# A change to a kernel

A Trainium2 kernel in raw Bass. Each change is traced through the code before it is run; then its result is given, and at the end why.

## The inputs

From the reference program:

~~~python
kernel_name = 'mk_conv_preact_d2_conv_nhwc128_6751e1'
~~~

The reference program's inputs, by name, type and shape:

~~~text
x: float32 [1, 512, 512, 128]
L0_conv_Wa1: float32 [128, 16]
L0_conv_ba1: float32 [16]
L0_conv_Wa2: float32 [128, 16]
L0_conv_ba2: float32 [16]
L0_conv_Wb1: float32 [128, 16]
L0_conv_bb1: float32 [16]
L0_conv_Wb2: float32 [128, 16]
L0_conv_bb2: float32 [16]
L0_conv_ln2_g: float32 [16]
L0_conv_ln2_b: float32 [16]
L0_conv_Wg: float32 [128, 128]
L0_conv_bg: float32 [128]
L0_conv_Wz: float32 [16, 128]
L0_conv_bz: float32 [128]
L1_conv_mask: float32 [1, 512, 512]
L1_conv_ln1_w: float32 [128]
L1_conv_ln1_b: float32 [128]
L1_conv_pi_w: float32 [128, 128]
L1_conv_pi_b: float32 [128]
L1_conv_gi_w: float32 [128, 128]
L1_conv_gi_b: float32 [128]
L1_conv_ln2_w: float32 [64]
L1_conv_ln2_b: float32 [64]
L1_conv_po_w: float32 [128, 64]
L1_conv_po_b: float32 [128]
L1_conv_go_w: float32 [128, 64]
L1_conv_go_b: float32 [128]
~~~

## The kernel

This version passes the check below. Parts that the changes do not touch are left out, as marked.

~~~python
import concourse.bass as bass
from concourse import mybir
from contextlib import ExitStack
FP32 = mybir.dt.float32
BF16 = mybir.dt.bfloat16
FP16 = mybir.dt.float16
ALU = mybir.AluOpType
ACT = mybir.ActivationFunctionType
AX = mybir.AxisListType
P = 128
BANK = 512
GN_EPS = 1e-5
LN_EPS = 1e-5
class Scope:
    def __init__(self, nc, stack, tag):
        self.nc, self.stack, self.tag = nc, stack, tag
        self.handles = []
        stack.callback(self.clear)
    def sbuf(self, name, shape, dtype=FP32):
        return self.stack.enter_context(self.nc.sbuf_tensor(f"{self.tag}_{name}", shape, dtype))
    def psum(self, name, shape, dtype=FP32):
        return self.stack.enter_context(self.nc.psum_tensor(f"{self.tag}_{name}", shape, dtype))
    def sem(self, name):
        handle = self.nc.alloc_semaphore(name=f"{self.tag}_{name}")
        self.handles.append(handle)
        return handle
# ... lines 27 to 30 left out
    def sems(self, name, n):
        return [self.sem(f"{name}{i}") for i in range(n)]
def column(vector):
    return vector.rearrange("(p a) -> p a", a=1)
def prepare(nc, K, W, load_ahead):
    with ExitStack() as stack:
# ... lines 37 to 42 left out
        wide = s.sbuf("wide", [P, P])
# ... lines 44 to 50 left out
        loaded, built, turned, kept = s.sem("loaded"), s.sem("built"), s.sem("turned"), s.sem("kept")
        biased, centred, done = s.sem("biased"), s.sem("centred"), s.sem("done")
        rounded = s.sem("rounded")
        loads = [
# ... lines 55 to 63 left out
        ] + [(Wz[16 * k:16 * k + 16, :], W["Wz"]) for k in range(4)] + [
            (cols[16 * k:16 * k + 16, 9:10], column(W["ln2_g0"])) for k in range(4)] + [
            (K.bias4[32 * k + 16 * m:32 * k + 16 * m + 16, n:n + 1], column(W[name]))
            for k in range(4) for m, n, name in ((0, 0, "ba1"), (1, 0, "bb1"), (0, 1, "ba2"), (1, 1, "bb2"))]
# ... lines 68 to 77 stand in the diff
                def step(ins):
                    nonlocal n
                    ins.then_inc(built, 1)
                    n += 1
                    pool.wait_ge(built, n)
                def diagonal(tile, pattern, base=0, fill=1.0):
                    step(pool.affine_select(out=tile, in_=tile, compare_op=ALU.not_equal, fill=fill, base=base,
                                            pattern=pattern, channel_multiplier=1))
# ... lines 86 to 91 left out
                step(pool.affine_select(out=view, in_=view, compare_op=ALU.is_ge, fill=0.0, base=0,
# ... lines 93 to 101 stand in the diff
                step(pool.affine_select(out=K.halves[:, 64:128], in_=K.halves[:, 64:128], compare_op=ALU.is_ge,
                                        fill=0.0, base=-2, pattern=[[0, 64]], channel_multiplier=1))
                step(pool.memset(center16[:], -1.0 / 16))
                view = center16[:].rearrange("p (g c) -> p g c", c=16)
                step(pool.affine_select(out=view, in_=view, compare_op=ALU.is_ge, fill=0.0, base=0,
                                        pattern=[[-16, 4], [0, 16]], channel_multiplier=1))
# ... lines 108 to 114 stand in the diff
                pe.wait_ge(loaded, 16 * len(loads))
# ... lines 116 to 189 left out
def norm_from_moments(nc, s, block, K, moments, moments_ready):
    var, deviation = s.sbuf("gn_var", [P, 1]), s.sbuf("gn_dev", [P, 1])
    chain, var_ready, dev_ready = s.sem("gn_chain"), s.sem("gn_var_ready"), s.sem("gn_dev_ready")
    def vector_part(dve):
# ... lines 194 to 202 left out
        dve.reciprocal(K.gn_scale[:], deviation[:]).then_inc(chain, 1)
        dve.wait_ge(chain, 4)
        dve.scalar_tensor_tensor(K.gn_shift[:], K.gn_mean[:], -1.0, K.gn_scale[:], ALU.mult, ALU.mult).then_inc(chain, 1)
        dve.wait_ge(chain, 5)
    def scalar_part(act):
# ... lines 208 to 237 stand in the diff
            def _(sp):
                with sp.Fori(0, chunks // 2 - 1) as r:
                    for u in range(2):
# ... lines 241 to 246 stand in the diff
                    for u in range(2):
                        dve.wait_ge(loaded[u], r * 16 + 16)
                        for g in range(BY_DVE):
# ... lines 250 to 273 left out
            def _(pe):
                pe.wait_ge(wide_ready, 1)
                for m in range(2):
                    pe.matmul(moments[:, m:m + 1], wide[:, m, :, :].rearrange("p g c -> p (g c)"), K.mean_col[:],
                              start=True, stop=True).then_inc(moments_ready, 1)
            @block.scalar
            def _(act):
                def chunk(r, u):
                    act.wait_ge(loaded[u], r * 16 + 16)
                    if not isinstance(r, int) or r or u:
# ... lines 284 to 290 stand in the diff
                for u in range(2):
                    chunk(0, u)
                with act.Fori(1, chunks // 2) as r:
# ... lines 294 to 296 left out
def block_of(nc):
    def run(build):
# ... lines 299 to 338 stand in the diff
                    for k in range(GROUPS):
                        reload(r, k)
                    for half in range(2):
# ... lines 342 to 377 left out
                def step(r, g, end=None):
                    for h in range(2):
                        if end is None or g + 2 < end:
                            turn(r, g + 2, h)
                        if end is None or g + 1 < end:
                            product(r, g + 1, h)
# ... lines 384 to 394 left out
            def _(act):
                act.sem_inc(sig, 2)
                act.sem_inc(opened, 1)
                def round_high(r, g, h):
                    act.wait_ge(turned, r * PAIRS + (2 * g + h + 1))
                    if h == 0:
                        act.wait_ge(done, r * PAIRS + (2 * g + 2))
                    act.activation(high[:, g % GROUPS, 2 * h:2 * h + 2, :], x_ps[:, (2 * g + h) % SLOTS, :, 0:N], ACT.Copy,
                                   scale=K.gn_scale[:]).then_inc(rounded, 1)
# ... lines 404 to 413 left out
                def step(r, g, end=None):
                    sigmoid(r, g)
                    if end is None or g + 3 < end:
                        round_high(r, g + 3, 0)
                    if end is None or g + 2 < end:
                        open_first(r, g + 2)
                    if end is None or g + 3 < end:
                        round_high(r, g + 3, 1)
                for g in range(2):
                    for h in range(2):
                        round_high(0, g, h)
                act.wait_ge(folded, 2)
                open_first(0, 0)
# ... lines 427 to 432 stand in the diff
                for g in range(TAIL):
                    step(REPS - 1, g, TAIL)
            @block.vector
            def _(dve):
                dve.sem_inc(rest_ready, SLOTS)
# ... lines 438 to 442 left out
                def rest(r, g, h):
                    dve.wait_ge(rounded, r * PAIRS + (2 * g + h + 1))
                    dve.scalar_tensor_tensor(low[:, g % GROUPS, 2 * h:2 * h + 2, :], x_ps[:, (2 * g + h) % SLOTS, :, 0:N], K.gn_scale[:],
                                             high[:, g % GROUPS, 2 * h:2 * h + 2, :], ALU.mult, ALU.subtract).then_inc(rest_ready, 1)
                def multiply(r, g):
                    dve.wait_ge(done, r * PAIRS + (2 * g + 2 + 2 * GROUPS))
                    dve.wait_ge(opened, r * GROUPS + (g + 2))
                    dve.wait_ge(sig, r * GROUPS + (g + 1))
# ... lines 451 to 461 stand in the diff
                with dve.Fori(0, REPS - 1) as r:
# ... lines 463 to 466 left out
def stage3_triangle(nc, K, ab_d, z_d, N):
    RB, C, SLOTS = N // P, 16, 3
    UNITS, CHUNK = 2 * RB, C // 2
# ... lines 470 to 479 left out
        total, total2 = s.sbuf("total", [P, RB, N]), s.sbuf("total2", [P, RB, N])
        parts = ab[:].rearrange("p x m h k j -> p (x m h k) j").rearrange("p (x h c) j -> p x h c j", x=2, h=2)
        def square(c, n):
            return z[:, C - 1, 2 + n % 2, :] if c + 1 < C else raw[:, 2, n % 2, :]
        z_ps = s.psum("z_ps", [P, RB, BANK])
        t_ps = s.psum("t_ps", [P, 4, BANK])
        loaded, stored = s.sems("loaded", SLOTS), s.sems("stored", 2)
        turned, rounded, rest_ready, product, taken, squared, summed, summed2 = [
            s.sem(n) for n in ("turned", "rounded", "rest_ready", "product", "taken", "squared", "summed", "summed2")]
        zeroed, meant, scaled, var_ready, dev_ready, inverted, cleared, normed, z_rounded, z_split = [
            s.sem(n) for n in ("zeroed", "meant", "scaled", "var_ready", "dev_ready", "inverted", "cleared", "normed", "z_rounded", "z_split")]
# ... lines 491 to 604 left out
                def rest(c, v):
                    dve.wait_ge(rounded, UNITS * c + ORDER.index(v) + 1)
                    src = t_ps[:, v, 0:N] if v < RB else raw[:, (2 * c + 1) % SLOTS, v % RB, :]
                    dve.tensor_tensor(ab[:, c % 2, v // RB, 1, v % RB, :], src, ab[:, c % 2, v // RB, 0, v % RB, :],
                                      ALU.subtract).then_inc(rest_ready, 1)
# ... lines 610 to 622 left out
                def variance(ib):
                    dve.wait_ge(summed2, RB * (C - 2) + ib + 1)
                    dve.tensor_scalar(total2[:, ib, :], total2[:, ib, :], 1.0 / C, LN_EPS, ALU.mult, ALU.add).then_inc(scaled, 1)
                    dve.wait_ge(scaled, ib + 1)
                    dve.wait_ge(meant, ib + 1)
                    dve.tensor_tensor(total2[:, ib, :], total2[:, ib, :], raw[:, 0, ib, :], ALU.subtract).then_inc(var_ready, 1)
# ... lines 629 to 653 left out
def stage4_layer0(nc, K, x, z_d, x1_d, N):
    CB, ROWS, U = N // P, 16, 4
    GROUPS = ROWS // U
    x_v = x.rearrange("(i p q) c -> p i q c", q=CB, p=P)
    with ExitStack() as stack:
        s = Scope(nc, stack, "s4")
        xt = s.sbuf("xt", [P, GROUPS, U, CB, P])
# ... lines 661 to 665 left out
        stats = s.sbuf("stats", [P, N, 6])
        mv = s.sbuf("mv", [P, 2])
        pair = s.sbuf("pair", [P, 2])
        Wg = s.sbuf("Wg", [P, P])
        bg = s.sbuf("bg", [P, 1])
# ... lines 671 to 673 left out
        loaded, z_loaded, stored = s.sems("loaded", GROUPS), s.sems("z_loaded", GROUPS), s.sems("stored", GROUPS)
        turned, kept, g_prod, z_prod, sig, mixed, added, counted = [
            s.sem(n) for n in ("turned", "kept", "g_prod", "z_prod", "sig", "mixed", "added", "counted")]
        padded, folded, shifted, moments_ready, chain = s.sem("padded"), s.sem("folded"), s.sem("shifted"), s.sem("moments_ready"), s.sem("chain")
        @block_of(nc)
        def _(block):
# ... lines 680 to 783 left out
                def step(r, i, last=False):
                    if not (last and i + 2 >= ROWS):
                        mix(r, i + 2)
                    statistics(r, i)
# ... lines 788 to 803 left out
            def _(pool):
                pool.memset(zt[64:128, :, :, :], 0.0).then_inc(padded, 1)
                pool.sem_inc(added, 8)
                with pool.Fori(0, N // ROWS) as r:
                    for i in range(ROWS):
                        if i % U == 0:
                            pool.wait_ge(stored[i // U], r * 16 + 16)
                        pool.wait_ge(counted, r * ROWS + (i + 1))
                        pool.wait_ge(mixed, r * ROWS + (i + 3))
                        pool.tensor_tensor(x1T[:, i // U, i % U, :], gz[:, i % 4, :], xT[:, i % 8, :], ALU.add).then_inc(added, 1)
# ... lines 814 to 820 stand in the diff
        xt = s.sbuf("xt", [P, GROUPS, U, N])
# ... lines 822 to 842 stand in the diff
            s.sem(n) for n in ("spread", "scaled", "rounded", "rest_ready", "g_done", "p_done", "sig", "h_ready", "masked")]
        @block_of(nc)
        def _(block):
            @block.sync
            def _(sp):
                def load(r, k):
                    sp.dma_start(xt[:, k, :, :], x1_d[bass.ds(r * BODY + U * k, U)].rearrange("i p j -> p i j")).then_inc(loaded[k], 16)
# ... lines 850 to 853 left out
                def group(r, k, last=False):
                    sp.wait_ge(scaled, r * PAIRS + (2 * k + 2 + PAIRS))
                    if not last:
                        load(r + 1, k)
                    sp.wait_ge(masked, r * GROUPS + (k + 1))
# ... lines 859 to 865 stand in the diff
                sp.wait_ge(mask_turned, 1)
                sp.dma_start(mask_d, mask_p[:]).then_inc(mask_kept, 16)
# ... lines 868 to 881 stand in the diff
                act.sem_inc(sig, 1)
                def affine(r, k):
                    r, k = r + k // GROUPS, k % GROUPS
# ... lines 885 to 892 stand in the diff
                def round_high(r, n):
                    act.wait_ge(scaled, r * PAIRS + (n + 1 + PAIRS))
                    act.wait_ge(p_done, r * PAIRS + (n + 1))
                    act.activation(high[:, n % 4, :, :], xc[:, n % 4, :, :], ACT.Identity).then_inc(rounded, 1)
# ... lines 897 to 900 left out
                def step(r, n, last=False):
# ... lines 902 to 906 left out
                    if n % BLOCK == 5 and not (last and n + 3 >= PAIRS):
                        keep_rows(r, (n + 3) // BLOCK)
                    if n % 2 == 1 and not (last and n + 1 + LEAD >= PAIRS):
# ... lines 910 to 915 stand in the diff
                for k in range(5, LEAD // 2 + 1):
# ... lines 917 to 922 stand in the diff
                for n in range(PAIRS):
                    step(REPS - 1, n, last=True)
            @block.gpsimd
            def _(pool):
                def rest(r, n):
                    pool.wait_ge(rounded, r * PAIRS + (n + 1))
                    pool.tensor_tensor(low[:, n % 4, :, :], xc[:, n % 4, :, :], high[:, n % 4, :, :], ALU.subtract).then_inc(rest_ready, 1)
# ... lines 930 to 936 stand in the diff
                    if n % 2 == 1:
                        hide(r, n // 2)
                pool.sem_inc(rest_ready, 4)
# ... lines 940 to 946 stand in the diff
                    for n in range(PAIRS):
# ... lines 948 to 951 left out
            def _(dve):
# ... lines 953 to 990 stand in the diff
                    if n % BLOCK == 5 and chained:
                        invert(r, (n + 3) // BLOCK)
                    if not (last and n + 2 >= PAIRS):
                        scale(r, n + 2)
                    if n % BLOCK == 5 and chained:
                        split_high(r, (n + 3) // BLOCK)
# ... lines 997 to 1008 stand in the diff
                for n in range(BLOCK, LEAD - 1):
                    statistics(0, n)
                scale(0, 0)
# ... lines 1012 to 1018 left out
            def _(pe):
                pe.sem_inc(p_done, 4)
                def turn(r, n):
                    if n % 2 == 0:
                        pe.wait_ge(affined, r * GROUPS + (n // 2 + 1))
                    for row in range(2 * n, 2 * n + 2):
                        pe.wait_ge(counted, r * BODY + (row + 1))
                        for q in range(CB):
                            last = pe.transpose(x_ps[:, row % 2, q * P:(q + 1) * P],
                                                xt[:, row // U % GROUPS, row % U, q * P:(q + 1) * P], K.ident[:])
                        last.then_inc(turned, 1)
# ... lines 1030 to 1045 stand in the diff
                            done = pe.matmul(dst[:, j, 0:N], weights[:, w, :], part[:, n % 4, j, :], start=first, stop=last)
                    return done
                def project(r, n):
                    pe.wait_ge(rest_ready, r * PAIRS + (n + 5))
# ... lines 1050 to 1073 left out
                    step(REPS - 1, n, last=True)
def stage6_triangles(nc, K, h_d, mask_d, y_d, r_d, N):
# ... lines 1076 to 1082 stand in the diff
        s = Scope(nc, stack, "s6")
# ... lines 1084 to 1087 left out
        total, total2 = s.sbuf("total", [P, RB, N]), s.sbuf("total2", [P, RB, N])
        parts = s.sbuf("parts", [P, RB, 2, N], FP16)
        y_ps = s.psum("y_ps", [P, RB, BANK])
        t_ps = s.psum("t_ps", [P, 4, BANK])
        loaded, stored = s.sems("loaded", GROUP), s.sems("stored", GROUP)
        mask_loaded, hidden, turned, rounded, rest_ready = [
            s.sem(n) for n in ("mask_loaded", "hidden", "turned", "rounded", "rest_ready")]
        zeroed, product, copied, summed, squared, summed2, chain, scaled, var_ready, dev_ready, inverted, part_ready, parts_ready, parts_stored = [
            s.sem(n) for n in ("zeroed", "product", "copied", "summed", "squared", "summed2", "chain", "scaled", "var_ready", "dev_ready",
                               "inverted", "part_ready", "parts_ready", "parts_stored")]
        def number(t, r, u):
            return r * GROUP + (HALF * t + u)
        def units(t, r, u, v):
            return r * (GROUP * UNITS[t]) + (HALF * UNITS[0] * t + UNITS[t] * u + v)
# ... lines 1102 to 1113 left out
        def _(block):
            @block.sync
            def _(sp):
                def load(t, r, u):
                    first = r * GROUP + (2 * HALF * t + u)
                    sp.dma_start(at[:, u, :, :], h_v[bass.ds(first, 1)].rearrange("a m b j -> m (a b) j")).then_inc(loaded[u], 16)
                    sp.dma_start(bt[:, u, :, :], h_v[bass.ds(first + HALF, 1)].rearrange("a m b j -> m (a b) j")).then_inc(loaded[u], 16)
# ... lines 1121 to 1146 left out
                for u in range(GROUP):
                    sp.wait_ge(stored[u], D // GROUP * 16 + 16)
                sp.wait_ge(parts_stored, 16)
            @block.gpsimd
# ... lines 1151 to 1156 stand in the diff
                channels(pool, hide)
            @block.tensor
            def _(pe):
# ... lines 1160 to 1168 left out
                def channel(t, r, u):
                    after = following(t, r, u)
                    pe.wait_ge(rest_ready, units(t, r, u, UNITS[t]))
                    for ib in range(RB):
                        pe.wait_ge(summed2, number(t, r, u) * RB + (ib + 1))
                        terms = [(kb, a, b) for kb in range(RB) for a, b in ((0, 0), (0, 1), (1, 0))]
                        for m, (kb, a, b) in enumerate(terms):
                            last = pe.matmul(y_ps[:, ib, 0:N], ab[:, u % 2, 0, a, kb, ib * P:(ib + 1) * P],
# ... lines 1177 to 1183 stand in the diff
                channels(pe, channel)
            @block.scalar
            def _(act):
                def round_high(t, r, u, v):
# ... lines 1188 to 1190 left out
                    else:
                        m, half = v // 2, slice(v % 2 * 2, v % 2 * 2 + 2)
                        if v % 2 == 0:
                            act.wait_ge(hidden, number(t, r, u) * 2 + (m + 1))
                        act.activation(ab[:, u % 2, m, 0, half, :], (at, bt)[m][:, u, half, :], ACT.Copy).then_inc(rounded, 1)
                def square(n, ib):
                    act.wait_ge(summed, n)
                    act.activation(y_ps[:, ib, 0:N], y_ps[:, ib, 0:N], ACT.Square).then_inc(squared, 1)
# ... lines 1199 to 1214 stand in the diff
                for u in range(2):
                    act.wait_ge(stored[u], D // GROUP * 16 + 16)
# ... lines 1217 to 1226 left out
            def _(dve):
# ... lines 1228 to 1230 left out
                def rest(t, r, u, v):
# ... lines 1232 to 1235 left out
                    else:
                        m, half = v // 2, slice(v % 2 * 2, v % 2 * 2 + 2)
                        dve.tensor_tensor(ab[:, u % 2, m, 1, half, :], (at, bt)[m][:, u, half, :], ab[:, u % 2, m, 0, half, :],
                                          ALU.subtract).then_inc(rest_ready, 1)
                def add_square(n, ib):
                    dve.wait_ge(squared, n)
# ... lines 1242 to 1257 stand in the diff
                for ib in range(RB):
                    dve.wait_ge(summed2, RB * (D - 1) + (ib + 1 + RB))
                    dve.tensor_scalar(total2[:, ib, :], total2[:, ib, :], 1.0 / D, LN_EPS, ALU.mult, ALU.add).then_inc(scaled, 1)
# ... lines 1261 to 1271 left out
def stage7_layer1(nc, K, y_d, r_d, x1_d, out, N):
    CB, PAIRS, U = N // P, 8, 4
    GROUPS, REPS = 2 * PAIRS // U, N // (2 * PAIRS)
# ... lines 1275 to 1288 left out
        r_ps = s.psum("r_ps", [P, 2, BANK])
        p_ps = s.psum("p_ps", [P, 2, BANK])
        g_ps = s.psum("g_ps", [P, 2, BANK])
        o_ps = s.psum("o_ps", [P, 2, BANK])
        y_loaded, x_loaded, stored = s.sems("y_loaded", GROUPS), s.sems("x_loaded", GROUPS), s.sems("stored", GROUPS)
        spread, scaled, rounded, rest_ready, g_done, p_done, sig, mixed, added, turned, kept = [
            s.sem(n) for n in ("spread", "scaled", "rounded", "rest_ready", "g_done", "p_done", "sig", "mixed", "added", "turned", "kept")]
# ... lines 1296 to 1344 left out
                def step(r, n, last=False):
                    if not (last and n + 4 >= PAIRS):
                        spread_scale(r, n + 4)
                    if not (last and n + 2 >= PAIRS):
                        project(r, n + 2)
                    turn(r, n)
# ... lines 1351 to 1368 left out
                def rest(r, n):
                    dve.wait_ge(rounded, r * PAIRS + (n + 1))
                    dve.tensor_tensor(low[:, n % 4, :], yn[:, n % 4, :], high[:, n % 4, :], ALU.subtract).then_inc(rest_ready, 1)
# ... lines 1372 to 1377 left out
                def step(r, n, last=False):
                    if not (last and n + 4 >= PAIRS):
                        scale(r, n + 4)
                    if not (last and n + 2 >= PAIRS):
                        mix(r, n + 2)
                    if not (last and n + 4 >= PAIRS):
                        rest(r, n + 4)
# ... lines 1385 to 1400 left out
                def round_high(r, n):
                    act.wait_ge(scaled, r * PAIRS + (n + 3))
                    act.wait_ge(p_done, r * PAIRS + (n + 1))
                    act.activation(high[:, n % 4, :], yn[:, n % 4, :], ACT.Identity).then_inc(rounded, 1)
# ... lines 1405 to 1450 left out
def pair_layers(nc, x, W, out):
    N = x.shape[0]
    x_flat = x.rearrange("i j c -> (i j) c")
    out_flat = out.rearrange("i j c -> (i j) c")
    RB = N // P
    ab_d = nc.dram_tensor("ab_d", [N, 32, N], FP32, kind="Internal").ap()
    z_d = nc.dram_tensor("z_d", [32, N, N], FP16, kind="Internal").ap()
    x1_d = nc.dram_tensor("x1_d", [N, P, N], FP32, kind="Internal").ap()
    h_d = nc.dram_tensor("h_d", [N, P, N], FP32, kind="Internal").ap()
    mask_d = nc.dram_tensor("mask_d", [P, RB * N], FP32, kind="Internal").ap()
    y_d = nc.dram_tensor("y_d", [N, 64, N], FP32, kind="Internal").ap()
    r_d = nc.dram_tensor("r_d", [N, 2, N], FP16, kind="Internal").ap()
    with ExitStack() as stack:
        s = Scope(nc, stack, "k")
# ... lines 1465 to 1471 stand in the diff
        K.Wg, K.bg = s.sbuf("Wg", [P, P]), s.sbuf("bg", [P, 1])
        K.Wz, K.z_bias = s.sbuf("Wz", [P, P], FP16), s.sbuf("z_bias", [P, 1])
# ... lines 1474 to 1481 stand in the diff
        stage6_triangles(nc, K, h_d, mask_d, y_d, r_d, N)
# ... lines 1483 to 1492 left out
def kernel(**inputs):
# ... lines 1494 to 1498 left out
    def give(name, array):
        array = np.ascontiguousarray(array)
        arrays[f"in_{name}"] = array
        return nc.dram_tensor(f"in_{name}", array.shape, FP32, kind="ExternalInput").ap()
# ... lines 1503 to 1509 left out
~~~

## The check

Each version is built for the chip and then run in the instruction-level simulator with its race detector on. The run must end, and the outputs must be finite and agree with the reference within bounds. A version can fail by a data race, a semaphore race, a deadlock, NaN or inf, wrong values, a read of memory that it has not written, or a refusal by the build. The simulator fills memory that was never written with NaN and refuses most reads of bytes that still belong to an earlier tile.

## Change 1, to the kernel above

~~~diff
--- before.py
+++ after.py
@@ -68,10 +68,14 @@
         with nc.Block() as block:
             @block.sync
             def _(sp):
+                for dst, src in loads[0::2]:
+                    sp.dma_start(dst, src).then_inc(loaded, 16)
                 load_ahead(sp)
-                for dst, src in loads:
-                    sp.dma_start(dst, src).then_inc(loaded, 16)
                 sp.wait_ge(loaded, 16 * len(loads))
+            @block.scalar
+            def _(act):
+                for dst, src in loads[1::2]:
+                    act.dma_start(dst, src).then_inc(loaded, 16)
             @block.gpsimd
             def _(pool):
                 n = 0
@@ -93,9 +97,9 @@
                                         pattern=[[-4, 32], [0, 4]], channel_multiplier=1))
                 step(pool.affine_select(out=view, in_=view, compare_op=ALU.is_ge, fill=0.0, base=3,
                                         pattern=[[4, 32], [0, 4]], channel_multiplier=-1))
-                step(pool.memset(K.select64[:], 0.0))
-                for part in range(2):
-                    diagonal(K.select64[:], [[-1, 64]], base=-64 * part, fill=1.0 / 2048)
+                step(pool.memset(K.select32[:], 0.0))
+                for part in range(4):
+                    diagonal(K.select32[:], [[-1, 32]], base=-32 * part, fill=1.0 / 2048)
                 step(pool.memset(K.halves[:], 1.0 / 2048))
                 step(pool.affine_select(out=K.halves[:, 0:64], in_=K.halves[:, 0:64], compare_op=ALU.is_ge, fill=0.0,
                                         base=1, pattern=[[0, 64]], channel_multiplier=-1))
@@ -108,7 +112,7 @@
                 step(pool.affine_select(out=view, in_=view, compare_op=ALU.is_ge, fill=0.0, base=15,
                                         pattern=[[16, 4], [0, 16]], channel_multiplier=-1))
                 pool.memset(K.mean_col[:], 1.0 / P).then_inc(built, 1)
-            BUILT = 17
+            BUILT = 19
             @block.tensor
             def _(pe):
                 pe.wait_ge(built, BUILT)
@@ -208,30 +212,30 @@
         act.wait_ge(var_ready, 1)
         act.activation(deviation[:], var[:], ACT.Sqrt).then_inc(dev_ready, 1)
     return vector_part, scalar_part
-def stage1_statistics(nc, K, W, x, N):
-    T, BY_ACT = 128, 8
+def stage1_statistics(nc, K, W, x, N, ahead):
+    T, BY_ACT = 128, 6
     BY_DVE = 32 - BY_ACT
     chunks = N * N // P // T
     x_v = x.rearrange("(p n t) c -> n p t c", p=P, t=T)
     with ExitStack() as stack:
         s = Scope(nc, stack, "s1")
         xt = s.sbuf("xt", [P, 2, T, P])
-        stats = s.sbuf("stats", [P, BY_DVE, chunks, 6])
-        junk = s.sbuf("junk", [P, 2 * BY_ACT, T * 4])
-        sums, total = s.sbuf("sums", [P, 2, BY_ACT, chunks]), s.sbuf("total", [P, 2, BY_ACT])
-        mv = s.sbuf("mv", [P, BY_DVE, 2])
-        square = s.sbuf("square", [P, BY_DVE])
-        wide = s.sbuf("wide", [P, 2, 32, 4])
-        moments = s.psum("moments", [P, 2])
         loaded = s.sems("loaded", 2)
-        used, aggregated, wide_ready, moments_ready = s.sem("used"), s.sem("aggregated"), s.sem("wide_ready"), s.sem("moments_ready")
-        summed, reduced = s.sem("summed"), s.sem("reduced")
         def load(sp, r, u):
             sp.dma_start(xt[:, u, :, :], x_v[bass.ds(r * 2 + u, 1)].rearrange("a p t c -> p (a t) c")).then_inc(loaded[u], 16)
         def load_ahead(sp):
             for u in range(2):
                 load(sp, 0, u)
         prepare(nc, K, W, load_ahead)
+        stats = s.sbuf("stats", [P, BY_DVE, chunks, 6])
+        unused = s.sbuf("unused", [P, BY_ACT, T * 4], BF16), s.psum("unused_ps", [P, BY_ACT, T * 4])
+        sums, total = s.sbuf("sums", [P, 2, BY_ACT, chunks]), s.sbuf("total", [P, 2, BY_ACT])
+        mv = s.sbuf("mv", [P, BY_DVE, 2])
+        square = s.sbuf("square", [P, BY_DVE])
+        wide = s.sbuf("wide", [P, 2, 32, 4])
+        moments = s.psum("moments", [P, 2])
+        used, aggregated, wide_ready, moments_ready = s.sem("used"), s.sem("aggregated"), s.sem("wide_ready"), s.sem("moments_ready")
+        summed, reduced = s.sem("summed"), s.sem("reduced")
         with nc.Block() as block:
             norm_vector, norm_scalar = norm_from_moments(nc, s, block, K, moments, moments_ready)
             @block.sync
@@ -241,6 +245,8 @@
                         sp.wait_ge(used, r * 2 + (u + 1))
                         sp.wait_ge(summed, r * 2 + (u + 1))
                         load(sp, r + 1, u)
+                for k in range(ahead.GROUPS):
+                    ahead.load(sp, 0, k)
             @block.vector
             def _(dve):
                 with dve.Fori(0, chunks // 2) as r:
@@ -284,7 +290,7 @@
                         act.wait_ge(summed, r * 2 + u)
                     for g in range(BY_ACT):
                         for m, func in enumerate((ACT.Identity, ACT.Square)):
-                            last = act.activation(junk[:, 2 * g + m, :].rearrange("p (t c) -> p t c", c=4),
+                            last = act.activation(unused[m][:, g, :].rearrange("p (t c) -> p t c", c=4),
                                                   xt[:, u, :, 4 * (BY_DVE + g):4 * (BY_DVE + g) + 4], func,
                                                   accum_out=sums[:, m, g, bass.ds(r * 2 + u, 1)])
                     last.then_inc(summed, 1)
@@ -299,40 +305,49 @@
         with nc.Block() as block:
             build(block)
     return run
-def stage2_gates(nc, K, x, ab_d, N):
-    CB, U, GROUPS, SLOTS = N // P, 4, 6, 3
+class Input:
+    pass
+def gates_input(nc, stack, x, N):
+    s = Scope(nc, stack, "s2in")
+    e = Input()
+    e.U, e.GROUPS = 4, 6
+    CB = N // P
+    x_v = x.rearrange("(i p q) c -> p i q c", q=CB, p=P)
+    e.xt = s.sbuf("xt", [P, e.GROUPS, e.U, CB, P])
+    e.loaded = s.sems("loaded", e.GROUPS)
+    def load(sp, r, k):
+        sp.dma_start(e.xt[:, k, :, :, :], x_v[:, bass.ds((r * e.GROUPS + k) * e.U, e.U)]).then_inc(e.loaded[k], 16)
+    e.load = load
+    return e
+def stage2_gates(nc, K, ahead, ab_d, N):
+    CB, U, GROUPS, SLOTS = N // P, ahead.U, ahead.GROUPS, 3
+    xt, loaded, load = ahead.xt, ahead.loaded, ahead.load
     TOTAL = N // U
     REPS, PAIRS = TOTAL // GROUPS, 2 * GROUPS
     TAIL = TOTAL - (REPS - 1) * GROUPS
     REST = TOTAL - REPS * GROUPS
-    x_v = x.rearrange("(i p q) c -> p i q c", q=CB, p=P)
     ab_v = ab_d.rearrange("(g j) c k -> (j c) g k", j=U)
     with ExitStack() as stack:
         s = Scope(nc, stack, "s2")
-        xt = s.sbuf("xt", [P, GROUPS, U, CB, P])
         high, low = s.sbuf("high", [P, GROUPS, U, N], FP16), s.sbuf("low", [P, GROUPS, U, N], FP16)
         first, gate = s.sbuf("first", [P, 2, N]), s.sbuf("gate", [P, 2, N])
         ab = s.sbuf("ab", [P, 2, 3, N])
-        bias = s.sbuf("bias", [P, 2])
+        bias, bias_gate = s.sbuf("bias", [P, 2]), s.sbuf("bias_gate", [P, 1])
         x_ps = s.psum("x_ps", [P, SLOTS, 2, BANK])
         p_ps = s.psum("p_ps", [P, 2, BANK])
-        loaded, stored = s.sems("loaded", GROUPS), s.sems("stored", 2)
+        stored = s.sems("stored", 2)
         shifted, folded, turned, rounded, rest_ready, done, opened, gated, sig = [
             s.sem(n) for n in ("shifted", "folded", "turned", "rounded", "rest_ready", "done", "opened", "gated", "sig")]
         @block_of(nc)
         def _(block):
             @block.sync
             def _(sp):
-                def load(r, k):
-                    sp.dma_start(xt[:, k, :, :, :], x_v[:, bass.ds((r * GROUPS + k) * U, U)]).then_inc(loaded[k], 16)
                 def reload(r, k):
                     sp.wait_ge(turned, r * PAIRS + (2 * k + 2))
-                    load(r + 1, k)
+                    load(sp, r + 1, k)
                 def store(r, half, n=3):
                     sp.wait_ge(sig, r * GROUPS + (3 * half + n + 2))
                     sp.dma_start(ab_v[:, bass.ds(r * GROUPS + 3 * half, n), :], ab[:, half, 0:n, :]).then_inc(stored[half], 16)
-                for k in range(GROUPS):
-                    load(0, k)
                 for half in range(2):
                     sp.sem_inc(stored[half], 16)
                 with sp.Fori(0, REPS - 1) as r:
@@ -427,6 +442,7 @@
                 round_high(0, 2, 0)
                 open_first(0, 1)
                 round_high(0, 2, 1)
+                act.activation(bias_gate[:], K.bg[:], ACT.Sigmoid)
                 with act.Fori(0, REPS - 1) as r:
                     for g in range(GROUPS):
                         step(r, g)
@@ -451,11 +467,10 @@
                     dve.scalar_tensor_tensor(gate[:, g % 2, :], p_ps[:, 1, 0:N], bias[:, 1:2], first[:, g % 2, :],
                                              ALU.add, ALU.mult).then_inc(gated, 1)
                 def step(r, g, end=None):
-                    if end is None or g + 2 < end:
-                        rest(r, g + 2, 0)
                     multiply(r, g)
                     if end is None or g + 2 < end:
-                        rest(r, g + 2, 1)
+                        for h in range(2):
+                            rest(r, g + 2, h)
                 for g in range(2):
                     for h in range(2):
                         rest(0, g, h)
@@ -814,7 +829,7 @@
 def stage5_project(nc, K, x1_d, mask, mask_d, h_d, N):
     CB, BODY, U = N // P, 32, 4
     PAIRS, GROUPS, REPS = BODY // 2, BODY // U, N // BODY
-    BLOCK = 8
+    BLOCK, HS = 8, 4
     LEAD = 12
     with ExitStack() as stack:
         s = Scope(nc, stack, "s5")
@@ -822,21 +837,23 @@
         xc = s.sbuf("xc", [P, 4, 2, N])
         high, low = s.sbuf("high", [P, 4, 2, N], FP16), s.sbuf("low", [P, 4, 2, N], FP16)
         gate = s.sbuf("gate", [P, 2, 2, N])
-        h = s.sbuf("h", [P, 2, U, N])
+        h = s.sbuf("h", [P, HS, U, N])
         mask_b = s.sbuf("mask_b", [P, 2, 2, N])
         mask_raw, mask_p = s.sbuf("mask_raw", [P, CB * N]), s.sbuf("mask_p", [P, CB * N])
-        select = s.sbuf("select", [P, 64, P], FP16)
-        stats = s.sbuf("stats", [P, 2, 16, 2, 6])
-        var, dev, rstd = s.sbuf("var", [P, 64]), s.sbuf("dev", [P, 64]), s.sbuf("rstd", [P, 64])
-        parts = s.sbuf("parts", [P, 2, 64], FP16)
+        select = s.sbuf("select", [P, 32, P], FP16)
+        stats = s.sbuf("stats", [P, 2, 2, BLOCK, 2, 6])
+        dev, rstd = s.sbuf("dev", [P, 64]), s.sbuf("rstd", [P, 64])
+        parts = s.sbuf("parts", [P, 2, 2, 32], FP16)
+        eps, unused = s.sbuf("eps", [P, 1]), s.sbuf("unused", [P, 1])
         rows = s.sbuf("rows", [P, 2, P], FP16)
         x_ps = s.psum("x_ps", [P, 2, BANK])
         r_ps = s.psum("r_ps", [P, 2, BANK])
         p_ps = s.psum("p_ps", [P, 2, BANK])
         g_ps = s.psum("g_ps", [P, 2, BANK])
         parts_ps = r_ps[:, 0, 0:64].bitcast(FP16)
-        loaded, stored, mask_loaded = s.sems("loaded", GROUPS), s.sems("stored", 2), s.sems("mask_loaded", 2)
+        loaded, stored, mask_loaded = s.sems("loaded", GROUPS), s.sems("stored", HS), s.sems("mask_loaded", 2)
         mask_in, mask_turned, mask_kept, selected = [s.sem(n) for n in ("mask_in", "mask_turned", "mask_kept", "selected")]
+        eps_ready = s.sem("eps_ready")
         affined, turned, counted, chain, dev_ready, parts_ready, parts_turned, rows_ready = [
             s.sem(n) for n in ("affined", "turned", "counted", "chain", "dev_ready", "parts_ready", "parts_turned", "rows_ready")]
         spread, scaled, rounded, rest_ready, g_done, p_done, sig, h_ready, masked = [
@@ -859,7 +876,7 @@
                     if not (last and k + 2 >= GROUPS):
                         load_mask(r, k + 2)
                     sp.wait_ge(h_ready, r * PAIRS + (2 * k + 2 + 2))
-                    sp.dma_start(h_d[bass.ds(r * BODY + U * k, U)].rearrange("i p j -> p i j"), h[:, k % 2, :, :]).then_inc(stored[k % 2], 16)
+                    sp.dma_start(h_d[bass.ds(r * BODY + U * k, U)].rearrange("i p j -> p i j"), h[:, k % HS, :, :]).then_inc(stored[k % HS], 16)
                 sp.dma_start(mask_raw[:], mask.rearrange("(p b) j -> p (b j)", b=CB)).then_inc(mask_in, 16)
                 for k in range(GROUPS):
                     load(0, k)
@@ -868,14 +885,15 @@
                 sp.wait_ge(mask_kept, 16)
                 for k in range(2):
                     load_mask(0, k)
+                for k in range(HS):
                     sp.sem_inc(stored[k], 16)
                 with sp.Fori(0, REPS - 1) as r:
                     for k in range(GROUPS):
                         group(r, k)
                 for k in range(GROUPS):
                     group(REPS - 1, k, last=True)
-                for k in range(2):
-                    sp.wait_ge(stored[k], REPS * GROUPS // 2 * 16 + 16)
+                for k in range(HS):
+                    sp.wait_ge(stored[k], REPS * GROUPS // HS * 16 + 16)
             @block.scalar
             def _(act):
                 act.sem_inc(parts_turned, 1)
@@ -885,8 +903,11 @@
                     act.wait_ge(loaded[k], r * 16 + 16)
                     act.activation(xt[:, k, :, :], xt[:, k, :, :], ACT.Identity, bias=K.gn_shift[:], scale=K.gn_scale[:]).then_inc(affined, 1)
                 def deviation(r, b):
-                    act.wait_ge(chain, r * 6 + (3 * b + 1))
-                    act.activation(dev[:], var[:], ACT.Sqrt).then_inc(dev_ready, 1)
+                    act.wait_ge(counted, r * BODY + (16 * b + 18))
+                    if not (isinstance(r, int) and r + b == 0):
+                        act.wait_ge(chain, r * 4 + 2 * b)
+                    spreads = stats[:, b % 2, :, :, :, :].rearrange("p t n a (e k) -> p (t n a e) k", k=3)
+                    act.activation(dev[:], spreads[:, :, 2], ACT.Sqrt, bias=eps[:], scale=1.0 / P).then_inc(dev_ready, 1)
                 def keep_rows(r, b):
                     act.wait_ge(parts_turned, r * 2 + (b + 2))
                     act.activation(rows[:, b % 2, :], parts_ps, ACT.Identity).then_inc(rows_ready, 1)
@@ -910,6 +931,7 @@
                         affine(r, (n + 1 + LEAD) // 2)
                 for k in range(4):
                     affine(0, k)
+                act.wait_ge(eps_ready, 1)
                 deviation(0, 0)
                 affine(0, 4)
                 keep_rows(0, 0)
@@ -917,6 +939,7 @@
                     affine(0, k)
                 round_high(0, 0)
                 round_high(0, 1)
+                act.activation(unused[:], K.bg[:], ACT.Sigmoid)
                 with act.Fori(0, REPS - 1) as r:
                     for n in range(PAIRS):
                         step(r, n)
@@ -930,7 +953,7 @@
                 def hide(r, k):
                     pool.wait_ge(mask_loaded[k % 2], r * (GROUPS // 2 * 16) + (k // 2 * 16 + 16))
                     pool.wait_ge(h_ready, r * PAIRS + (2 * k + 1 + 2))
-                    pool.tensor_tensor(h[:, k % 2, 0:2, :], h[:, k % 2, 0:2, :], mask_b[:, k % 2, :, :], ALU.mult).then_inc(masked, 1)
+                    pool.tensor_tensor(h[:, k % HS, 0:2, :], h[:, k % HS, 0:2, :], mask_b[:, k % 2, :, :], ALU.mult).then_inc(masked, 1)
                 def step(r, n, last=False):
                     if not (last and n + 2 >= PAIRS):
                         rest(r, n + 2)
@@ -940,7 +963,7 @@
                 pool.wait_ge(mask_in, 16)
                 pool.tensor_copy(mask_p[:].rearrange("m (b q p) -> m b p q", q=CB, p=P),
                                  mask_raw[:].rearrange("m (b p q) -> m b p q", q=CB, p=P)).then_inc(mask_turned, 1)
-                pool.tensor_copy(select[:], K.select64[:].rearrange("p (t a) -> p t a", a=1).to_broadcast([P, 64, P])).then_inc(selected, 1)
+                pool.tensor_copy(select[:], K.select32[:].rearrange("p (t a) -> p t a", a=1).to_broadcast([P, 32, P])).then_inc(selected, 1)
                 rest(0, 0)
                 rest(0, 1)
                 with pool.Fori(0, REPS - 1) as r:
@@ -953,38 +976,36 @@
                 dve.sem_inc(scaled, PAIRS)
                 dve.sem_inc(counted, 2)
                 dve.sem_inc(h_ready, 2)
+                dve.memset(eps[:], LN_EPS).then_inc(eps_ready, 1)
                 def statistics(r, n):
                     for row in range(2 * n, 2 * n + 2):
                         dve.wait_ge(turned, r * BODY + (row + 1))
                         for a in range(2):
-                            last = dve.bn_stats(stats[:, row // 16 % 2, row % 16, a, :],
+                            last = dve.bn_stats(stats[:, row // 16 % 2, row % 2, row // 2 % BLOCK, a, :],
                                                 x_ps[:, row % 2, 2 * a * P:(2 * a + 2) * P].rearrange("p (e c) -> p c e", c=P))
                         last.then_inc(counted, 1)
-                def variance(r, b):
-                    dve.wait_ge(counted, r * BODY + (16 * b + 18))
-                    dve.tensor_scalar(var[:].rearrange("p (i a e) -> p i a e", a=2, e=2), stats[:, b % 2, :, :, 2::3],
-                                      1.0 / P, LN_EPS, ALU.mult, ALU.add).then_inc(chain, 1)
                 def invert(r, b):
                     dve.wait_ge(dev_ready, r * 2 + (b + 1))
                     dve.reciprocal(rstd[:], dev[:]).then_inc(chain, 1)
                 def split_high(r, b):
-                    dve.wait_ge(chain, r * 6 + (3 * b + 2))
+                    dve.wait_ge(chain, r * 4 + (2 * b + 1))
                     dve.wait_ge(parts_turned, r * 2 + (b + 1))
-                    dve.tensor_scalar(parts[:, 0, :], rstd[:], 128.0, None, ALU.mult).then_inc(chain, 1)
+                    dve.tensor_scalar(parts[:, :, 0, :], rstd[:].rearrange("p (t u) -> p t u", t=2), 128.0, None, ALU.mult).then_inc(chain, 1)
                 def split_low(r, b):
-                    dve.wait_ge(chain, r * 6 + (3 * b + 3))
-                    dve.scalar_tensor_tensor(parts[:, 1, :], rstd[:], 128.0, parts[:, 0, :], ALU.mult, ALU.subtract).then_inc(parts_ready, 1)
+                    dve.wait_ge(chain, r * 4 + (2 * b + 2))
+                    dve.scalar_tensor_tensor(parts[:, :, 1, :], rstd[:].rearrange("p (t u) -> p t u", t=2), 128.0, parts[:, :, 0, :],
+                                             ALU.mult, ALU.subtract).then_inc(parts_ready, 1)
                 def scale(r, n):
-                    dve.wait_ge(spread, r * PAIRS + (n + 1))
+                    dve.wait_ge(spread, r * (2 * PAIRS) + (2 * n + 2))
                     dve.wait_ge(rest_ready, r * PAIRS + (n + 1))
                     k = n // 2 % GROUPS
                     dve.tensor_tensor(xc[:, n % 4, :, :], xt[:, k, 2 * (n % 2):2 * (n % 2) + 2, :], r_ps[:], ALU.mult).then_inc(scaled, 1)
                 def gate_h(r, n):
                     if n % 2 == 0:
-                        dve.wait_ge(stored[n // 2 % 2], r * (GROUPS // 2 * 16) + (n // 4 * 16 + 16))
+                        dve.wait_ge(stored[n // 2 % HS], r * (GROUPS // HS * 16) + (n // (2 * HS) * 16 + 16))
                     dve.wait_ge(sig, r * PAIRS + (n + 2))
                     dve.wait_ge(p_done, r * PAIRS + (n + 5))
-                    dve.scalar_tensor_tensor(h[:, n // 2 % 2, 2 * (n % 2):2 * (n % 2) + 2, :], p_ps[:], K.pi_bias[:],
+                    dve.scalar_tensor_tensor(h[:, n // 2 % HS, 2 * (n % 2):2 * (n % 2) + 2, :], p_ps[:], K.pi_bias[:],
                                              gate[:, n % 2, :, :], ALU.add, ALU.mult).then_inc(h_ready, 1)
                 def step(r, n, last=False):
                     chained = not (last and n + 3 >= PAIRS)
@@ -997,12 +1018,9 @@
                         split_low(r, (n + 3) // BLOCK)
                     if not (last and n + LEAD - 1 >= PAIRS):
                         statistics(r, n + LEAD - 1)
-                    if n % BLOCK == 4 and not (last and n + 4 >= PAIRS):
-                        variance(r, (n + 4) // BLOCK)
                     gate_h(r, n)
                 for n in range(BLOCK):
                     statistics(0, n)
-                variance(0, 0)
                 invert(0, 0)
                 split_high(0, 0)
                 split_low(0, 0)
@@ -1030,16 +1048,18 @@
                 def turn_parts(r, b):
                     pe.wait_ge(parts_ready, r * 2 + (b + 1))
                     pe.wait_ge(scaled, r * PAIRS + (BLOCK * b + PAIRS))
-                    pe.transpose(parts_ps, parts[:].rearrange("p a t -> p (a t)"), K.ident_h[:]).then_inc(parts_turned, 1)
+                    pe.transpose(parts_ps, parts[:].rearrange("p t k u -> p (t k u)"), K.ident_h[:]).then_inc(parts_turned, 1)
                 def spread_scale(r, n):
                     if n % BLOCK == 0:
                         pe.wait_ge(rows_ready, r * 2 + (n // BLOCK + 1))
                     pe.wait_ge(scaled, r * PAIRS + (n + PAIRS))
-                    for m in range(2 * CB):
-                        t = 2 * CB * (n % BLOCK) + m
-                        last = pe.matmul(r_ps[:, m // CB, m % CB * P:(m % CB + 1) * P], select[:, t, :], rows[:, n // BLOCK % 2, :],
-                                         start=True, stop=True)
-                    last.then_inc(spread, 1)
+                    for q in range(CB):
+                        for t in range(2):
+                            half = slice(64 * t, 64 * t + 64)
+                            done = pe.matmul(r_ps[:, t, q * P:(q + 1) * P], select[half, CB * (n % BLOCK) + q, :],
+                                             rows[half, n // BLOCK % 2, :], start=True, stop=True)
+                            if q + 1 == CB:
+                                done.then_inc(spread, 1)
                 def product(dst, weights, n):
                     for w, part, first, last in ((0, high, True, False), (1, high, False, False), (0, low, False, True)):
                         for j in range(2):
@@ -1076,7 +1096,7 @@
     RB, D, HALF, GROUP = N // P, 64, 32, 4
     REPS = HALF // GROUP
     UNITS = (2 * RB, RB)
-    SLOTS = (((), (0, 1, 2, 3), (4, 5, 6), (7,)), ((0,), (1,), (2, 3), ()))
+    SLOTS = ((), (0, 1, 2, 3), (4, 5, 6), (7,))
     y_v = y_d.rearrange("(p b) d j -> d p b j", b=RB)
     h_v = h_d.rearrange("(m b) c j -> c m b j", b=RB)
     with ExitStack() as stack:
@@ -1151,6 +1171,8 @@
             def _(pool):
                 def hide(t, r, u):
                     pool.wait_ge(loaded[u], r * 32 + (REPS * 32 * t + 32))
+                    if t == 1:
+                        pool.wait_ge(rest_ready, units(1, r, u - 3, UNITS[1]))
                     for operand in (at, bt):
                         pool.tensor_tensor(operand[:, u, 2:4, :], operand[:, u, 2:4, :], mask[:], ALU.mult).then_inc(hidden, 1)
                 pool.wait_ge(mask_loaded, 16)
@@ -1177,7 +1199,7 @@
                                              ab[:, u % 2, 1, b, kb, :], start=m == 0, stop=m == len(terms) - 1)
                         last.then_inc(product, 1)
                         if after[0] == 0 and ib + 1 < RB:
-                            for v in SLOTS[0][ib + 1]:
+                            for v in SLOTS[ib + 1]:
                                 turn(*after, v)
                 for v in range(UNITS[0]):
                     turn(0, 0, 0, v)
@@ -1199,16 +1221,21 @@
                 def channel(t, r, u):
                     after = following(t, r, u)
                     act.wait_ge(stored[u], r * 16 + (REPS * 16 * t + 16))
+                    first = number(t, r, u) * RB + 1
+                    if after[0] == 1:
+                        for v in range(UNITS[1]):
+                            round_high(*after, v)
                     for ib in range(RB):
-                        n = number(t, r, u) * RB + (ib + 1)
-                        if after[0] < 2:
-                            for v in SLOTS[after[0]][ib]:
+                        if after[0] == 0:
+                            for v in SLOTS[ib]:
                                 round_high(*after, v)
-                        if ib:
-                            square(n - 1, ib - 1)
-                        act.wait_ge(product, n)
+                            if ib:
+                                square(first + ib - 1, ib - 1)
+                        act.wait_ge(product, first + ib)
                         act.activation(y[:, u, ib, :], y_ps[:, ib, 0:N], ACT.Copy).then_inc(copied, 1)
-                    square(n, RB - 1)
+                        if after[0] and ib:
+                            square(first + ib - 1, ib - 1)
+                    square(first + RB - 1, RB - 1)
                 for v in range(UNITS[0]):
                     round_high(0, 0, 0, v)
                 channels(act, channel)
@@ -1242,16 +1269,21 @@
                     dve.tensor_tensor(total2[:, ib, :], total2[:, ib, :], y_ps[:, ib, 0:N], ALU.add).then_inc(summed2, 1)
                 def channel(t, r, u):
                     after = following(t, r, u)
+                    first = number(t, r, u) * RB + 1
+                    if after[0] == 1:
+                        for v in range(UNITS[1]):
+                            rest(*after, v)
                     for ib in range(RB):
-                        n = number(t, r, u) * RB + (ib + 1)
-                        if after[0] < 2:
-                            for v in SLOTS[after[0]][ib]:
+                        if after[0] == 0:
+                            for v in SLOTS[ib]:
                                 rest(*after, v)
-                        if ib:
-                            add_square(n - 1, ib - 1)
-                        dve.wait_ge(copied, n)
+                            if ib:
+                                add_square(first + ib - 1, ib - 1)
+                        dve.wait_ge(copied, first + ib)
                         dve.tensor_tensor(total[:, ib, :], total[:, ib, :], y_ps[:, ib, 0:N], ALU.add).then_inc(summed, 1)
-                    add_square(n, RB - 1)
+                        if after[0] and ib:
+                            add_square(first + ib - 1, ib - 1)
+                    add_square(first + RB - 1, RB - 1)
                 for v in range(UNITS[0]):
                     rest(0, 0, 0, v)
                 channels(dve, channel)
@@ -1465,7 +1497,7 @@
         K = Constants()
         K.ident, K.ident_h = s.sbuf("ident", [P, P]), s.sbuf("ident_h", [P, P], FP16)
         K.group_mean = s.sbuf("group_mean", [P, P])
-        K.select64, K.halves = s.sbuf("select64", [P, 64], FP16), s.sbuf("halves", [4, P], FP16)
+        K.select32, K.halves = s.sbuf("select32", [P, 32], FP16), s.sbuf("halves", [4, P], FP16)
         K.mean_col = s.sbuf("mean_col", [P, 1])
         K.Wab_high, K.Wab_low = s.sbuf("Wab_high", [P, 64], FP16), s.sbuf("Wab_low", [P, 64], FP16)
         K.Wab4, K.bias4 = s.sbuf("Wab4", [P, 2, P]), s.sbuf("bias4", [P, 2])
@@ -1474,8 +1506,10 @@
         K.Wpi, K.Wgi, K.pi_bias, K.gi_bias = s.sbuf("Wpi", [P, 2, P], FP16), s.sbuf("Wgi", [P, 2, P], FP16), s.sbuf("pi_bias", [P, 1]), s.sbuf("gi_bias", [P, 1])
         K.Wpo, K.Wgo, K.po_bias, K.go_bias = s.sbuf("Wpo", [P, 2, P], FP16), s.sbuf("Wgo", [P, 2, P], FP16), s.sbuf("po_bias", [P, 1]), s.sbuf("go_bias", [P, 1])
         K.gn_mean, K.gn_scale, K.gn_shift = s.sbuf("gn_mean", [P, 1]), s.sbuf("gn_scale", [P, 1]), s.sbuf("gn_shift", [P, 1])
-        stage1_statistics(nc, K, W, x_flat, N)
-        stage2_gates(nc, K, x_flat, ab_d, N)
+        with ExitStack() as inputs:
+            gates = gates_input(nc, inputs, x_flat, N)
+            stage1_statistics(nc, K, W, x_flat, N, gates)
+            stage2_gates(nc, K, gates, ab_d, N)
         stage3_triangle(nc, K, ab_d, z_d, N)
         stage4_layer0(nc, K, x_flat, z_d, x1_d, N)
         stage5_project(nc, K, x1_d, W["mask"], mask_d, h_d, N)
~~~

### Trace

1. The diff, hunk by hunk (N = 512, since stage 5 cuts a 512-wide row with a in 0, 1; so CB = RB = 4).
- prepare: `loads` is split over the sync and scalar queues, one semaphore `loaded`.
- `select64` [P,64] becomes `select32` [P,32]; two more diagonals; `BUILT` 17 to 19.
- Stage 1: `BY_ACT` 8 to 6; buffers allocated after prepare; `junk` becomes a BF16 SBUF tile and a 6-bank PSUM tile; stage 2's first loads are issued there.
- Stage 2: `xt`, `loaded`, `load` come from `ahead`; a Sigmoid into `bias_gate`; DVE order changes.
- Stage 5: four `h` slots, new `stats` and `parts` layouts, variance folded into Sqrt with `eps`, K=64 matmuls, new `chain` and `spread` counts.
- Stage 6: flat `SLOTS`, a new wait in `hide`, reordered rounding and squares.
- pair_layers: the `gates` stack.

2. prepare. Can a wait be met by the wrong DMAs? The printed waits on `loaded` ask for `16 * len(loads)`, the full total; even and odd slices together are the whole list. No partial count is used, and sync's wait also covers the scalar queue's transfers before the tiles are freed. Lines 116 to 189 are left out, so any other scalar program there is unseen.

3. Select. Each `diagonal` fills where p - 32*part - t = 0, so `select32[p,t]` = 1/2048 where p mod 32 = t. Before: one memset and two diagonals; now one and four, two extra `step`s, and 17 + 2 = 19. Closed.

4. Stage 1 space. Bytes per partition:
- gates `xt` 6*4*4*128*4 = 49152; s1 `xt` 2*128*128*4 = 131072;
- `stats` 26*16*6*4 = 9984; `unused` 6*512*2 = 6144; `sums` 768; `total` 48; `mv` 208; `square` 104; `wide` 1024; two norm columns 8;
- K about 5.7 KB.

The sum is about 204.2 KB against about 212,800 bytes usable, which fits by over 8 KB. In prepare the new-style total before its own tiles is about 186 KB, leaving some 27 KB for small weight tiles. PSUM: `unused_ps` is 6*2 KiB, `moments` falls in a seventh bank; eight exist.

5. Stage 1 operands. `unused[1]` receives fp32 from ScalarE, and the Trainium skill's PSUM page allows 4-byte ScalarE writes. BF16 goes only to SBUF. Does BF16 output spoil the sums? The activation-table page of the Trainium skill says the accumulator adds the fp32 results, and `sums` is FP32. Each g is one bank, touched by ScalarE alone; TensorE's `moments` are elsewhere. Groups 26..31 go to ScalarE, 0..25 to DVE.

6. Early loads. `ahead.load(sp, 0, k)` for k = 0..5 writes the gates tile, which lies outside both s1 and prepare, and raises `e.loaded[k]`, owned by the outer scope. Stage 2 no longer issues load(0,k), so each slot still counts 16 per load; `reload` passes `sp`. Any other use of `load` in lines 342 to 377 is left out.

7. Stage 2 order on DVE: now multiply(g), rest(g+2,0), rest(g+2,1). Is there a cycle? multiply(g) needs product(g,1) and open_first(g).
- PE step g-1: product(g,*) needs rest(g,*), made in DVE step g-2; turn(g+1,*) needs slots freed by rests up to (g,0); a reuse of the gate bank needs multiply(g-1). All lie earlier.
- ACT step g-2: sigmoid(g-2) needs multiply(g-2); round_high(g+1,0) needs turn(g+1,0); then open_first(g).

Then rest(g+2,0) needs ACT step g-1's round_high, fed by PE step g's turn(g+2,0), whose slot was freed by rest(g,1). rest(g+2,1) also needs open_first(g+1), fed by product(g+1,0), whose rests were DVE step g-1. At g=0 the preamble supplies rests 0 and 1. No cycle. `low` is rewritten only after `rounded`, which follows `done` of six groups earlier. The bounds of product and turn are partly left out; the slot counts used follow from three x_ps slots.

8. Sigmoid warmers. `bias_gate` and `unused` are written once and read nowhere. They read `K.bg`, a K constant; its write is not among the printed lines, so that is unseen.

9. Stage 5 statistics. bn_stats writes row's entry at `[row // 16 % 2, row % 2, row // 2 % BLOCK, a]`; the view flattens to t*32 + 4n + 2a + e, and element 2 of each triple is taken: 64 values, scaled 1/P, plus eps. `eps` is written by DVE and `act.wait_ge(eps_ready, 1)` precedes the first deviation. Has bn_stats finished? `counted` starts at 2, and 16b+18 is sixteen rows more per block. Overwrite: pair 16 reuses half 0 at DVE step 5, after the preamble's `invert(0, 0)` waited `dev_ready`; pair 24 reuses half 1 at step 13, after invert(1) at step 5. Closed.

10. `chain`. Per block now invert and split_high: 2, so 4 per repetition. split_high waits 4r+2b+1, split_low 4r+2b+2, and deviation 4r+2b, i.e. the preceding block's invert has read `dev`. For r=0, b=0 it is skipped. Does deviation fire late? Its rows for b=1 end with statistics(15), at DVE step 4, where variance used to stand; invert is at step 5. No new cycle.

11. Scale spreading. `parts` flattens to partition 64t + 32k + u; the transpose gives `rows` the same. `select[half, 4*(n%8)+q]` picks u = 4(n%8)+q for k = 0 and 1, adding high and low, with 128/2048 as before. Output goes to `r_ps[:, t, ...]`, row 2n+t. Different row tiles may not write one PSUM bank at once (the Trainium skill's PSUM page); here t=0 writes bank 0 only and t=1 bank 1 only. `spread` rises twice per n; scale waits 2n+2, with 32 per repetition. Each increment sits on the last matmul of its bank.

12. `h` slots. gate_h(8) waits stored[0] >= 32: the initial 16 plus store k=0. Two stores per slot per repetition give 32, matching `GROUPS // HS * 16`; the end waits REPS*32+16. Store, hide and gate_h all use `k % HS` or `n // 2 % HS`. Stage total is about 181 KB.

13. Stage 6 hide. For t=1 channel c = 4r+u the wait is 256+4c-8: rests through channel c-3. c=0 gives 248 (t=0 channel 30), c=1 gives 252, c=2 gives 256. Those rests run in DVE channels up to c-4 on t=1, and need only earlier hides. ACT first needs hide(c) in channel c-1. No cycle.

14. Stage 6 order. Where `after[0] == 1`, in channel n ACT rounds all four units of n+1 first. Is `ab` slot (n+1)%2 free? ACT's last copy of n-1 waited for its last product. PE's product(n, ib) needs rest(n) from the channel before and `summed2` of n-1. Then copy(ib), total add, square(ib-1), add_square(ib-1), each by counts first+ib and first+ib-1; the last is number*4+4. Bank ib passes ACT, DVE, ACT, DVE, PE through semaphores. The last channel (after[0]=2) rounds nothing but still squares. `SLOTS[ib + 1]` matches the flat tuple.

15. Weighing. No fault was found on the printed lines. The riskiest new access is ScalarE reading `stats` directly, closed by `act.wait_ge(counted, r * BODY + (16 * b + 18))` for its writes and by invert's `dev_ready` wait for its reuse. What remains open is unseen text only. The forecast is a pass.

Verdict before the run: it passes the check (chance of passing: 85 in 100).

### Result

The version passed the check. It also gave the right result on a Trainium2 chip.

## Why change 1 passed

A near version was refused by the build:

~~~text
AssertionError: ran out of PSUM while allocating tensor w_ps_b (dt.float32[128, 512])
  line 1511, in pair_layers: stage1_statistics(nc, K, W, x_flat, N, gates)
  line 238, in stage1_statistics: prepare(nc, K, W, load_ahead)
  line 49, in prepare: ps_b = s.psum("ps_b", [P, BANK])
  line 22, in psum: return self.stack.enter_context(self.nc.psum_tensor(f"{self.tag}_{name}", shape, dtype))
~~~

From that version to this one:

~~~diff
--- before.py
+++ after.py
@@ -221,4 +221,11 @@
         s = Scope(nc, stack, "s1")
         xt = s.sbuf("xt", [P, 2, T, P])
+        loaded = s.sems("loaded", 2)
+        def load(sp, r, u):
+            sp.dma_start(xt[:, u, :, :], x_v[bass.ds(r * 2 + u, 1)].rearrange("a p t c -> p (a t) c")).then_inc(loaded[u], 16)
+        def load_ahead(sp):
+            for u in range(2):
+                load(sp, 0, u)
+        prepare(nc, K, W, load_ahead)
         stats = s.sbuf("stats", [P, BY_DVE, chunks, 6])
         unused = s.sbuf("unused", [P, BY_ACT, T * 4], BF16), s.psum("unused_ps", [P, BY_ACT, T * 4])
@@ -228,13 +235,6 @@
         wide = s.sbuf("wide", [P, 2, 32, 4])
         moments = s.psum("moments", [P, 2])
-        loaded = s.sems("loaded", 2)
         used, aggregated, wide_ready, moments_ready = s.sem("used"), s.sem("aggregated"), s.sem("wide_ready"), s.sem("moments_ready")
         summed, reduced = s.sem("summed"), s.sem("reduced")
-        def load(sp, r, u):
-            sp.dma_start(xt[:, u, :, :], x_v[bass.ds(r * 2 + u, 1)].rearrange("a p t c -> p (a t) c")).then_inc(loaded[u], 16)
-        def load_ahead(sp):
-            for u in range(2):
-                load(sp, 0, u)
-        prepare(nc, K, W, load_ahead)
         with nc.Block() as block:
             norm_vector, norm_scalar = norm_from_moments(nc, s, block, K, moments, moments_ready)
~~~

The easiest place to break was PSUM in stage 1. `s.psum("unused_ps", [P, BY_ACT, T * 4])` with `BY_ACT = 6` and `T * 4` = 512 fp32 takes six 2 KiB banks, and `moments` takes a seventh. The Trainium skill's PSUM page gives eight banks.

`prepare` allocates PSUM too, such as the message's `ps_b = s.psum("ps_b", [P, BANK])`. Its `with ExitStack() as stack:` gives that space back when it returns.

The passing version calls `prepare(nc, K, W, load_ahead)` before `unused` and `moments` are allocated, so the two demands never overlap. Only `xt` and `loaded`, which `load_ahead` needs, come earlier.

In the near version the call stood after those allocations. Seven banks were held, and the build stopped at `w_ps_b` inside `prepare`. Most likely one tile had taken the eighth bank; the lines just before `ps_b` are left out. The two hunks move only the `loaded`, `load`, `load_ahead` and `prepare` lines, so the allocation order decides the case. The limit comes from the skill page and the refusal from the message.

The trace in hindsight. The right outcome, but the real risk was only half closed. Step 4 counted six banks plus `moments` in "a seventh bank" of eight, which is correct. It weighed `prepare` for SBUF only, and never asked what PSUM `prepare` holds or why it is called before `unused`. Step 15 ranked the `stats` read as riskiest, while the near run shows the allocation order to be the fragile point.

Steps 2, 6, 7 and 8 leaned on left-out lines. The pass settles those doubts for the simulator, and the chip run adds a right result on that chip.

To carry over. When a change adds a multi-bank PSUM tile to a stage that calls a helper with its own PSUM tiles, count the banks live at the call, in allocation order, against the eight.
